# A change to a kernel

A Trainium2 kernel in raw Bass. Each change is traced through the code before it is run; then its result is given, and at the end why.

## The inputs

From the reference program:

~~~python
kernel_name = 'mk_dlrm_tower_d1_rec_r8_4579c4'
~~~

The reference program's inputs, by name, type and shape:

~~~text
dense_ctx: float32 [512, 16]
ids: int32 [512, 32]
tbl_0: float32 [12500, 256]
tbl_1: float32 [1250, 256]
tbl_2: float32 [1000, 256]
tbl_3: float32 [12500, 256]
tbl_4: float32 [1250, 256]
tbl_5: float32 [1000, 256]
tbl_6: float32 [12500, 256]
tbl_7: float32 [1250, 256]
tbl_8: float32 [1250, 256]
tbl_9: float32 [1000, 256]
tbl_10: float32 [1250, 256]
tbl_11: float32 [1250, 256]
tbl_12: float32 [1250, 256]
tbl_13: float32 [1000, 256]
tbl_14: float32 [1000, 256]
tbl_15: float32 [1250, 256]
tbl_16: float32 [1250, 256]
tbl_17: float32 [12500, 256]
tbl_18: float32 [12500, 256]
tbl_19: float32 [12500, 256]
tbl_20: float32 [1000, 256]
tbl_21: float32 [1000, 256]
tbl_22: float32 [1000, 256]
tbl_23: float32 [1250, 256]
tbl_24: float32 [1000, 256]
tbl_25: float32 [1250, 256]
tbl_26: float32 [1000, 256]
tbl_27: float32 [1250, 256]
tbl_28: float32 [1250, 256]
tbl_29: float32 [1000, 256]
tbl_30: float32 [1250, 256]
tbl_31: float32 [1000, 256]
W_top1: float32 [512, 512]
b_top1: float32 [512]
W_top2: float32 [512, 256]
b_top2: float32 [256]
W_top3: float32 [256, 1]
~~~

## The kernel

This version passes the check below. Lines that stand in the diff are not repeated here, as marked.

~~~python
import concourse.bass as bass
from concourse import mybir
from contextlib import ExitStack
FIELDS = 32
DIM = 256
BATCH = 512
CONTEXT = 16
HIDDEN1 = 512
HIDDEN2 = 256
P = 128
LANES = P // FIELDS
HALVES = DIM // P
BLOCK = P
GROUPS = BLOCK // LANES
BLOCKS = BATCH // BLOCK
PAIR = 2
PAIRS = GROUPS // PAIR
QUAD = 4
QUADS = GROUPS // QUAD
PER_QUAD = QUAD // PAIR
OCTET = 8
OCTETS = GROUPS // OCTET
PER_OCTET = OCTET // PAIR
COLS = FIELDS // (P // FIELDS)
# ... lines 25 to 35 stand in the diff
    int32 = mybir.dt.int32
    ALU = mybir.AluOpType
    ACT = mybir.ActivationFunctionType
    ctx = ExitStack()
    with ctx:
        def sb(name, shape, dt=fp32):
            return ctx.enter_context(nc.sbuf_tensor(name, shape, dt))
        def ps(name, shape):
            return ctx.enter_context(nc.psum_tensor(name, shape, fp32))
        def sem(name):
            return ctx.enter_context(nc.semaphore(name))
        ids_sb = sb("ids_sb", [P, 1 + BLOCKS * GROUPS], int32)
        rows_now = [sb(f"rows_now{half}", [P, REFILL], int32) for half in range(2)]
# ... lines 49 to 57 stand in the diff
        w3_sb = sb("w3_sb", [P, N2])
        b1_sb = sb("b1_sb", [P, N1])
        b2_sb = sb("b2_sb", [P, N2])
        context_sb = sb("context_sb", [CONTEXT, BATCH])
        fold = sb("fold", [P, PART])
        parts = [sb(f"parts{i}", [P, 2, NARROW]) for i in range(2)]
        h1 = sb("h1", [P, N1, BLOCK])
        h2 = sb("h2", [P, N2, BLOCK])
        y = sb("y", [1, BATCH])
# ... lines 67 to 78 stand in the diff
        ident_set = sem("ident_set")
        gathered = [sem(f"gathered{s}") for s in range(GROUPS)]
        w1_in = sem("w1_in")
        w1c_in = sem("w1c_in")
        w2_in = sem("w2_in")
        w3_in = sem("w3_in")
        b1_in = sem("b1_in")
        b2_in = sem("b2_in")
        context_in = sem("context_in")
        transposed = sem("transposed")
        rounded = sem("rounded")
        rest_set = sem("rest_set")
# ... lines 91 to 100 stand in the diff
        y_done = sem("y_done")
# ... lines 102 to 108 stand in the diff
        stored = sem("stored")
        block = ctx.enter_context(nc.Block())
        @block.sync
        def _(sp):
            sp.dma_start(ids_sb[:, :], ids).then_inc(ids_in, 16)
            sp.dma_start(b1_sb[:, :], b1).then_inc(b1_in, 16)
            sp.dma_start(b2_sb[:, :], b2).then_inc(b2_in, 16)
            sp.dma_start(w3_sb[:, :], w3).then_inc(w3_in, 16)
            sp.dma_start(context_sb[:, :], context_t).then_inc(context_in, 16)
            sp.dma_start(w1c_sb[:, :], w1c).then_inc(w1c_in, 16)
            for i in range(W1_LOADS):
                sp.wait_ge(gathered[PAIR * (i + 1)], 16)
                planes = slice(i * COLS // W1_LOADS, (i + 1) * COLS // W1_LOADS)
                sp.dma_start(w1_sb[:, planes, :], w1[:, planes, :]).then_inc(w1_in, 16)
            sp.wait_ge(gathered[PAIR * (W1_LOADS + 1)], 16)
            sp.dma_start(w2_sb[:, :, :], w2.rearrange("(k p) m -> p k m", p=P)).then_inc(w2_in, 16)
            sp.wait_ge(y_copied, BLOCKS)
            sp.dma_start(out, y[:, :]).then_inc(stored, 16)
            sp.wait_ge(stored, 16)
        @block.gpsimd
        def _(pool):
            def gather(s):
                pool.indirect_dma_start(
                    emb[:, s, :], None, tables,
                    bass.IndirectOffsetOnAxis(ap=rows_now[s // REFILL][:, s % REFILL:s % REFILL + 1], axis=0),
                ).then_inc(gathered[s], 16)
            pool.memset(ident[:, :], 0.0).then_inc(ident_zero, 1)
            pool.wait_ge(ident_zero, 1)
            pool.affine_select(out=ident[:, :], in_=ident[:, :], compare_op=ALU.not_equal, fill=1.0,
                               base=0, pattern=[[-1, P]], channel_multiplier=1).then_inc(ident_set, 1)
            for s in range(GROUPS):
                if s % REFILL == 0:
                    pool.wait_ge(refilled[s // REFILL], 1)
                gather(s)
            with pool.Fori(1, BLOCKS) as t:
                for s in range(GROUPS):
                    if s % REFILL == 0:
                        pool.wait_ge(refilled[s // REFILL], t + 1)
                    if s % PAIR == 0:
                        pool.wait_ge(transposed, PAIRS * t + (s // PAIR + 1 - PAIRS))
# ... lines 149 to 167 stand in the diff
                for g in range(PAIR):
                    pe.wait_ge(gathered[PAIR * k + g], 16 * t + 16)
                    if g == 0 and not (first and k < 2):
                        pe.wait_ge(rest_set, PAIRS * t + (k - 1))
                    for h in range(HALVES):
                        done = nc.tensor.transpose(turned_ps[k % 2][:, g, h, :],
                                                   emb[:, PAIR * k + g, h * P:(h + 1) * P], ident[:, :])
                done.then_inc(transposed, 1)
            def dots(k, t, first_block=False):
                q, first = divmod(PAIR * k, QUAD)
                pe.wait_ge(rest_set, PAIRS * t + (k + 1))
                if first == 0 and not (first_block and q < 2):
                    pe.wait_ge(z_set, QUADS * t + (q - 1))
                for g in range(PAIR):
                    for h in range(HALVES):
                        parts_of_x = split[:, k % SPLIT_BUFS, g, h, :, :]
# ... lines 184 to 235 stand in the diff
                        done = nc.tensor.matmul(parts_ps[i][c * PART:(c + 1) * PART, :],
                                                z[:, j, q * PART:(q + 1) * PART],
                                                w1_sb[:, j, i * NARROW:(i + 1) * NARROW],
# ... lines 239 to 316 stand in the diff
            def columns(at):
                return slice(at, at + REFILL) if isinstance(at, int) else bass.ds(at, REFILL)
# ... lines 319 to 346 stand in the diff
                relu(h2[:, 0, :], h2_ps[0], b2_sb[:, 0:1]).then_inc(h2_dve, 1)
# ... lines 348 to 384 stand in the diff
            dve.wait_ge(ident_set, 1)
            nc.vector.tensor_reduce(fold[:, :], ident[:, :].rearrange("p (c s) -> p s c", c=PARTS),
                                    mybir.AxisListType.X, ALU.add).then_inc(fold_set, 1)
            dve.wait_ge(b1_in, 16)
            dve.wait_ge(b2_in, 16)
# ... lines 390 to 423 stand in the diff
                if not (first and q < 2):
                    act.wait_ge(z_set, QUADS * t + (q - 1))
                for lane in range(LANES):
                    of_lane = slice(lane * FIELDS, (lane + 1) * FIELDS)
# ... lines 428 to 465 stand in the diff
    i, j = np.triu_indices(FIELDS, k=1)
    at[(j // COLS) * FIELDS + i, j % COLS] = np.arange(len(i))
    at[(i // COLS) * FIELDS + j, i % COLS] = np.arange(len(i))
    return at
def kernel(**inputs):
    import numpy as np
    import concourse.bacc as bacc
    from concourse.bass_utils import run_bass_kernel_spmd
    tables = [np.asarray(inputs[f"tbl_{f}"]) for f in range(FIELDS)]
    first_row = np.concatenate([[0], np.cumsum([t.shape[0] for t in tables])[:-1]]).astype(np.int32)
    ids = np.asarray(inputs["ids"]).reshape(BLOCKS, OCTETS, LANES, OCTET, FIELDS)
    w1 = np.asarray(inputs["W_top1"])
    at = _pair_rows()
    w1_planes = np.zeros((P, COLS, HIDDEN1), w1.dtype)
    w1_planes[at >= 0] = w1[at[at >= 0]]
    arrays = {
        "ids": np.concatenate([np.tile(first_row, LANES).reshape(P, 1),
                               ids.transpose(2, 4, 0, 1, 3).reshape(P, BLOCKS * GROUPS)], axis=1),
        "tables": np.concatenate(tables, axis=0),
        "context_t": np.ascontiguousarray(np.asarray(inputs["dense_ctx"]).T),
        "w1": w1_planes,
        "w1c": np.ascontiguousarray(w1[-CONTEXT:]),
        "b1": np.ascontiguousarray(np.asarray(inputs["b_top1"]).reshape(N1, P).T),
        "w2": np.asarray(inputs["W_top2"]),
        "b2": np.ascontiguousarray(np.asarray(inputs["b_top2"]).reshape(N2, P).T),
        "w3": np.ascontiguousarray(np.asarray(inputs["W_top3"]).reshape(N2, P).T),
    }
    nc = bacc.Bacc("TRN2", target_bir_lowering=False, num_devices=1)
    args = [nc.dram_tensor(name, a.shape, mybir.dt.from_np(a.dtype), kind="ExternalInput").ap()
            for name, a in arrays.items()]
    out = nc.dram_tensor("y_out", (1, BATCH), mybir.dt.float32, kind="ExternalOutput").ap()
    dlrm_tower(nc, *args, out)
    r = run_bass_kernel_spmd(nc, [arrays], core_ids=[0])
    return r.results[0]["y_out"].reshape(BATCH, 1)
~~~

## The check

Each version is built for the chip and then run in the instruction-level simulator with its race detector on. The run must end, and the outputs must be finite and agree with the reference within bounds. A version can fail by a data race, a semaphore race, a deadlock, NaN or inf, wrong values, a read of memory that it has not written, or a refusal by the build. The simulator fills memory that was never written with NaN and refuses most reads of bytes that still belong to an earlier tile.

## Change 1, to the kernel above

~~~diff
--- before.py
+++ after.py
@@ -25,11 +25,11 @@
 N1 = HIDDEN1 // P
 N2 = HIDDEN2 // P
 SPLIT_BUFS = 4
-LAG = 2
 REFILL = GROUPS // 2
 PART = LANES * OCTET
 PARTS = P // PART
 NARROW = HIDDEN1 // 2
+FIRST_PARTS = PER_OCTET + 2
 W1_LOADS = 4
 def dlrm_tower(nc, ids, tables, context_t, w1, w1c, b1, w2, b2, w3, out):
     fp32 = mybir.dt.float32
@@ -49,9 +49,9 @@
         ident = sb("ident", [P, P])
         emb = sb("emb", [P, GROUPS, DIM])
         split = sb("split", [P, SPLIT_BUFS, PAIR, HALVES, 2, P], mybir.dt.float32r)
+        whole = sb("whole", [P, QUAD, HALVES, P])
         halved = sb("halved", [P, 2, QUAD, FIELDS])
         z = sb("z", [P, COLS, BLOCK])
-        z_before = sb("z_before", [P, COLS, BLOCK])
         w1_sb = sb("w1_sb", [P, COLS, HIDDEN1])
         w1c_sb = sb("w1c_sb", [CONTEXT, HIDDEN1])
         w2_sb = sb("w2_sb", [P, N1, HIDDEN2])
@@ -67,12 +67,11 @@
         turned_ps = [ps("turned_ps0", [P, PAIR, HALVES, P]), ps("turned_ps1", [P, PAIR, HALVES, P])]
         dots_ps = [ps(f"dots_ps{i}", [P, QUAD, 2, P]) for i in range(2)]
         tail_ps = [ps(f"tail_ps{i}", [P, 512]) for i in range(2)]
-        h1_ps = [tail_ps[n % 2][:, 0:BLOCK] for n in range(N1)]
+        parts_ps = [tail_ps[i][:, 0:NARROW] for i in range(2)]
+        folded_ps = [tail_ps[n // 2][:, NARROW + (n % 2) * PART:NARROW + (n % 2 + 1) * PART] for n in range(N1)]
+        late_folded_ps = [dots_ps[0][:, n, 0, 0:PART] for n in range(N1)]
         h2_ps = [tail_ps[m][:, 0:BLOCK] for m in range(N2)]
-        y_ps = tail_ps[0][0:1, BLOCK:2 * BLOCK]
-        parts_ps = [tail_ps[i][:, 0:NARROW] for i in range(2)]
-        folded_ps = [[dots_ps[q % 2][:, (n // 2) * (QUAD // 2) + n % 2, 0, 0:PART] for n in range(N1)]
-                     for q in range(OCTETS)]
+        y_ps = tail_ps[1][0:1, BLOCK:2 * BLOCK]
         ids_in = sem("ids_in")
         refilled = [sem("refilled0"), sem("refilled1")]
         ident_zero = sem("ident_zero")
@@ -91,10 +90,8 @@
         dotted = sem("dotted")
         halved_set = sem("halved_set")
         z_set = sem("z_set")
-        z_moved = sem("z_moved")
-        h1_done = sem("h1_done")
-        h1_dve = sem("h1_dve")
-        h1_act = sem("h1_act")
+        z_act = sem("z_act")
+        whole_set = sem("whole_set")
         h2_done = sem("h2_done")
         h2_dve = sem("h2_dve")
         h2_act = sem("h2_act")
@@ -102,7 +99,7 @@
         fold_set = sem("fold_set")
         parts_done = sem("parts_done")
         parts_set = [sem(f"parts_set{i}") for i in range(2)]
-        folded = sem("folded")
+        folded = [sem(f"folded{i}") for i in range(2)]
         folded_dve = sem("folded_dve")
         folded_act = sem("folded_act")
         y_copied = sem("y_copied")
@@ -149,19 +146,28 @@
                     if s % PAIR == 0:
                         pool.nop(nofuse=True)
                     gather(s)
-        def relu_step(k, last):
-            n, rest = (k - 4, 0) if last else divmod(k - 6, 2)
-            return n if 0 <= n < N1 and rest == 0 else None
-        def quad_step(k):
-            q, rest = divmod(k - LAG + 1, PER_QUAD)
-            return q - 1 if rest == 0 and q >= 1 else None
+        LAYER2 = FIRST_PARTS - 1
+        OUTPUT = LAYER2 + PER_OCTET
+        def octet_due(k, offset):
+            q, rest = divmod(k - FIRST_PARTS - offset, PER_OCTET)
+            return (None, None) if rest else (q % OCTETS, 1 if q < 0 else 0)
+        def due(k, offset, first, last):
+            q, back = octet_due(k, offset)
+            if q is None or k == PAIRS or (first and back) or (last and not back and q >= 2):
+                return []
+            return [(q, back)]
         def samples(t):
             return slice(t * BLOCK, (t + 1) * BLOCK) if isinstance(t, int) else bass.ds(t * BLOCK, BLOCK)
-        def octet_step(k, copy_parts, relu_folded):
-            if k in (12, 14):
-                copy_parts((k - 12) // 2)
-            if k in (13, 15):
-                relu_folded((k - 13) // 2)
+        def spread_whole(halve, lanes):
+            octet, place = divmod((QUADS - 1) * QUAD, OCTET)
+            for lane in lanes:
+                at_z = octet * PART + lane * OCTET + place
+                for c in range(P // FIELDS):
+                    at = lane * FIELDS + c * COLS
+                    dst = z[c * FIELDS:(c + 1) * FIELDS, :, at_z:at_z + QUAD]
+                    done = halve(dst.rearrange("p j g -> p g j"),
+                                 dots_ps[(QUADS - 1) % 2][lane * FIELDS:(lane + 1) * FIELDS, :, 0, at:at + COLS])
+            return done
         @block.tensor
         def _(pe):
             def transposes(k, t, first=False):
@@ -184,52 +190,24 @@
                         done = nc.tensor.matmul(dots_ps[q % 2][:, first + g, :, :], parts_of_x[:, 0, :],
                                                 parts_of_x, start=(h == 0), stop=(h == HALVES - 1))
                 done.then_inc(dotted, 1)
-            def first_layer(n, terms, before):
-                if n == 0 and 0 in terms:
-                    pe.wait_ge(z_moved, before + 1)
-                    pe.wait_ge(w1c_in, 16)
-                    pe.wait_ge(w1_in, 16 * W1_LOADS)
-                    pe.wait_ge(context_in, 16)
-                if n >= 2 and 0 in terms:
-                    pe.wait_ge((h1_dve, h1_act)[n % 2], N1 // 2 * before + n // 2)
-                for term in terms:
-                    if term < COLS:
-                        nc.tensor.matmul(h1_ps[n], w1_sb[:, term, n * P:(n + 1) * P], z_before[:, term, :],
-                                         start=(term == 0), stop=False)
-                    else:
-                        nc.tensor.matmul(h1_ps[n], w1c_sb[:, n * P:(n + 1) * P], context_sb[:, samples(before)],
-                                         start=False, stop=True).then_inc(h1_done, 1)
-            def second_layer(m):
-                pe.wait_ge(w2_in, 16)
-                for n in range(N1):
-                    done = nc.tensor.matmul(h2_ps[m], w2_sb[:, n, m * P:(m + 1) * P], h1[:, n, :],
-                                            start=(n == 0), stop=(n == N1 - 1))
-                done.then_inc(h2_done, 1)
-            def output(of):
-                pe.wait_ge(w3_in, 16)
-                for m in range(N2):
-                    pe.wait_ge((h2_dve, h2_act)[m], of + 1)
-                    done = nc.tensor.matmul(y_ps, w3_sb[:, m:m + 1], h2[:, m, :],
-                                            start=(m == 0), stop=(m == N2 - 1))
-                done.then_inc(y_done, 1)
-            def layers_step(k, t):
-                if 4 <= k < 4 + 2 * N1:
-                    n, half = divmod(k - 4, 2)
-                    first_layer(n, range(half * COLS // 2, COLS // 2 + half * (COLS // 2 + 1)), t - 1)
-                if k == 13:
-                    pe.wait_ge(h1_dve, N1 // 2 * t)
-                    pe.wait_ge(h1_act, N1 // 2 * t)
-                if k in (13, 14):
-                    second_layer(k - 13)
-                if k == 15:
-                    output(t - 1)
-            def octet_parts(q, i, t):
-                pe.wait_ge(z_set, QUADS * t + (QUADS // OCTETS) * (q + 1))
-                if q:
-                    pe.wait_ge(parts_set[i], q)
-                elif i == 0:
+            def whole_dots(groups):
+                for g in groups:
+                    for h in range(HALVES):
+                        x = whole[:, g, h, :]
+                        done = nc.tensor.matmul(dots_ps[(QUADS - 1) % 2][:, g, 0, :], x, x,
+                                                start=(h == 0), stop=(h == HALVES - 1))
+                return done
+            def octet_parts(q, i, t, first=False, elsewhere=False):
+                if i == 0:
+                    pe.wait_ge(z_set, QUADS * t + (QUADS // OCTETS) * (q + 1))
+                if not (first and q == 0):
+                    pe.wait_ge(parts_set[i], OCTETS * t + q)
+                    if not elsewhere:
+                        pe.wait_ge((folded_dve, folded_act)[i], OCTETS * t + q)
+                if q == 0 and not first:
+                    pe.wait_ge((h2_dve, h2_act)[i], t)
+                if q == 1 and i == 1 and not first:
                     pe.wait_ge(y_copied, t)
-                at = t * BLOCK + q * PART
                 for jj in range(COLS // PARTS):
                     for c in range(PARTS):
                         j = c * (COLS // PARTS) + jj
@@ -239,78 +217,97 @@
                                                 start=(jj == 0), stop=(jj == COLS // PARTS - 1))
                     for c in range(PARTS if jj == 0 else 0):
                         units = NARROW // PARTS
+                        at = t * BLOCK + q * PART
                         nc.tensor.matmul(parts_ps[i][c * PART:(c + 1) * PART, c * units:(c + 1) * units],
-                                         context_sb[:, at:at + PART],
+                                         context_sb[:, slice(at, at + PART) if isinstance(t, int) else bass.ds(at, PART)],
                                          w1c_sb[:, i * NARROW + c * units:i * NARROW + (c + 1) * units],
                                          start=False, stop=False, skip_group_check=True)
                 done.then_inc(parts_done, 1)
-            def octet_fold(q, t):
-                pe.wait_ge(fold_set, 1)
-                pe.wait_ge(z_set, QUADS * t + (q + 5))
-                if q >= 2:
-                    pe.wait_ge(folded_dve, q - 1)
-                    pe.wait_ge(folded_act, q - 1)
-                for n in range(N1):
-                    i, first = divmod(n * P, NARROW)
-                    if first == 0:
-                        pe.wait_ge(parts_set[i], q + 1)
-                    done = nc.tensor.matmul(folded_ps[q][n], parts[i][:, q % 2, first:first + P], fold[:, :],
+            def octet_fold(q, i, t, to=folded_ps):
+                pe.wait_ge(parts_set[i], OCTETS * t + (q + 1))
+                for n in range(i * N1 // 2, (i + 1) * N1 // 2):
+                    done = nc.tensor.matmul(to[n], parts[i][:, q % 2, n % 2 * P:(n % 2 + 1) * P], fold[:, :],
                                             start=True, stop=True)
-                    if first + P == NARROW:
-                        done.then_inc(folded, 1)
-            def last_step(k, t):
-                if 3 <= k < 3 + N1:
-                    first_layer(k - 3, range(COLS + 1), t - 1)
-                if k == 8:
-                    pe.wait_ge(h1_dve, N1 // 2 * t)
-                    pe.wait_ge(h1_act, N1 // 2 * t)
-                if k in (8, 9):
-                    second_layer(k - 8)
-                if k == 10:
-                    output(t - 1)
-                if k in (11, 13):
-                    octet_parts((k - 11) // 2, 0, t)
-                    octet_parts((k - 11) // 2, 1, t)
-                if k in (12, 14):
-                    octet_fold((k - 12) // 2, t)
-            def last_dots(k, t):
-                if k in (12, 14):
-                    pe.wait_ge(folded_dve, (k - 10) // 2)
-                    pe.wait_ge(folded_act, (k - 10) // 2)
-                dots(k, t)
+                done.then_inc(folded[i], 1)
+            def second_layer(of):
+                pe.wait_ge(folded_dve, OCTETS * of + OCTETS)
+                for m in range(N2):
+                    for n in range(N1):
+                        if m == 0 and n == N1 // 2:
+                            pe.wait_ge(folded_act, OCTETS * of + OCTETS)
+                        done = nc.tensor.matmul(h2_ps[m], w2_sb[:, n, m * P:(m + 1) * P], h1[:, n, :],
+                                                start=(n == 0), stop=(n == N1 - 1))
+                    done.then_inc(h2_done, 1)
+            def output(of):
+                for m in range(N2):
+                    pe.wait_ge((h2_dve, h2_act)[m], of + 1)
+                    done = nc.tensor.matmul(y_ps, w3_sb[:, m:m + 1], h2[:, m, :],
+                                            start=(m == 0), stop=(m == N2 - 1))
+                done.then_inc(y_done, 1)
+            def block_of(t, steps=PAIRS, first=False, last=False):
+                for k in range(steps):
+                    transposes(k, t, first)
+                    if k:
+                        dots(k - 1, t, first)
+                    elif not first:
+                        dots(PAIRS - 1, t - 1)
+                    if first and k == FIRST_PARTS:
+                        pe.wait_ge(fold_set, 1)
+                        pe.wait_ge(w1_in, 16 * W1_LOADS)
+                        pe.wait_ge(w1c_in, 16)
+                        pe.wait_ge(context_in, 16)
+                    for q, back in due(k, 0, first, last):
+                        octet_parts(q, 0, t - back, first)
+                    for q, back in due(k, 1, first, last):
+                        octet_parts(q, 1, t - back, first)
+                        octet_fold(q, 0, t - back)
+                    for q, back in due(k, 2, first, last):
+                        octet_fold(q, 1, t - back)
+                    if k == LAYER2 and not first:
+                        second_layer(t - 1)
+                    if k == OUTPUT and not first:
+                        pe.wait_ge(folded_act, OCTETS * t + 1)
+                        output(t - 1)
+            def whole_transposes(g, bank):
+                for h in range(HALVES):
+                    done = nc.tensor.transpose(turned_ps[bank][:, g % PAIR, h, :],
+                                               emb[:, GROUPS - QUAD + g, h * P:(h + 1) * P], ident[:, :])
+                done.then_inc(transposed, 1)
             pe.wait_ge(ident_set, 1)
-            for k in range(PAIRS):
-                transposes(k, 0, first=True)
-                if k >= LAG:
-                    dots(k - LAG, 0, first_block=True)
+            block_of(0, first=True)
+            pe.wait_ge(w2_in, 16)
+            pe.wait_ge(w3_in, 16)
             with pe.Fori(1, BLOCKS - 1) as t:
-                for k in range(PAIRS):
-                    transposes(k, t)
-                    if k < LAG:
-                        dots(k - LAG + PAIRS, t - 1)
-                    else:
-                        dots(k - LAG, t)
-                    layers_step(k, t)
+                block_of(t)
             t = BLOCKS - 1
-            for k in range(PAIRS):
-                transposes(k, t)
-                if k < LAG:
-                    dots(k - LAG + PAIRS, t - 1)
-                else:
-                    last_dots(k - LAG, t)
-                last_step(k, t)
-            last_dots(PAIRS - 2, t)
+            block_of(t, PAIRS - 3, last=True)
+            transposes(PAIRS - 3, t)
+            dots(PAIRS - 4, t)
             octet_parts(2, 0, t)
-            last_dots(PAIRS - 1, t)
+            transposes(PAIRS - 2, t)
+            dots(PAIRS - 3, t)
+            pe.wait_ge(gathered[GROUPS - 2], 16 * BLOCKS)
+            pe.wait_ge(rest_set, PAIRS * t + (PAIRS - 2))
+            whole_transposes(2, 1)
+            pe.wait_ge(whole_set, 1)
+            pe.wait_ge(z_set, QUADS * BLOCKS - 2)
+            whole_dots((0, 1)).then_inc(dotted, 1)
+            pe.wait_ge(gathered[GROUPS - 1], 16 * BLOCKS)
+            whole_transposes(3, 0)
+            pe.wait_ge(whole_set, 2)
+            whole_dots((2,))
+            pe.wait_ge(whole_set, 3)
+            whole_dots((3,)).then_inc(dotted, 1)
             octet_parts(2, 1, t)
-            octet_parts(3, 0, t)
-            octet_parts(3, 1, t)
-            octet_fold(2, t)
-            octet_fold(3, t)
-            pe.wait_ge(folded_dve, OCTETS)
-            pe.wait_ge(folded_act, OCTETS)
-            for m in range(N2):
-                second_layer(m)
+            pe.wait_ge(z_set, QUADS * BLOCKS - 1)
+            octet_fold(2, 0, t, late_folded_ps)
+            pe.wait_ge(z_act, 1)
+            octet_parts(3, 0, t, elsewhere=True)
+            octet_parts(3, 1, t, elsewhere=True)
+            octet_fold(2, 1, t, late_folded_ps)
+            octet_fold(3, 0, t)
+            octet_fold(3, 1, t)
+            second_layer(t)
             output(t)
         @block.vector
         def _(dve):
@@ -319,28 +316,34 @@
             def refill(half, at):
                 nc.vector.tensor_scalar(rows_now[half][:, :], ids_sb[:, at], ids_sb[:, 0:1], None,
                                         ALU.add).then_inc(refilled[half], 1)
-            def spread(q, t):
-                dve.wait_ge(halved_set, QUADS * t + (q + 1))
+            def spread(q, t, lanes, first=False):
                 octet, place = divmod(q * QUAD, OCTET)
-                for lane in range(LANES):
-                    first = octet * PART + lane * OCTET + place
+                if 0 in lanes:
+                    dve.wait_ge(halved_set, QUADS * t + (q + 1))
+                    if place == 0 and not first:
+                        dve.wait_ge(parts_done, 2 * OCTETS * t + (2 * (octet + 1) - 2 * OCTETS))
+                for lane in lanes:
+                    at_z = octet * PART + lane * OCTET + place
                     for c in range(P // FIELDS):
                         at = lane * FIELDS + c * COLS
                         of_lane = slice(lane * FIELDS, (lane + 1) * FIELDS)
-                        dst = z[c * FIELDS:(c + 1) * FIELDS, :, first:first + QUAD]
+                        dst = z[c * FIELDS:(c + 1) * FIELDS, :, at_z:at_z + QUAD]
                         done = nc.vector.tensor_tensor(dst.rearrange("p j g -> p g j"),
                                                        dots_ps[q % 2][of_lane, :, 1, at:at + COLS],
                                                        halved[of_lane, q % 2, :, c * COLS:(c + 1) * COLS], ALU.add)
-                done.then_inc(z_set, 1)
+                if LANES - 1 in lanes:
+                    done.then_inc(z_set, 1)
             def relu(dst, src, bias):
                 return nc.vector.tensor_scalar(dst, src, bias, 0.0, ALU.add, ALU.max)
-            def copy_parts(q):
-                dve.wait_ge(parts_done, 2 * q + 1)
+            def copy_parts(q, t):
+                dve.wait_ge(parts_done, 2 * OCTETS * t + (2 * q + 1))
                 nc.vector.tensor_copy(parts[0][:, q % 2, :], parts_ps[0]).then_inc(parts_set[0], 1)
-            def relu_folded(q):
-                dve.wait_ge(folded, 2 * q + 1)
+            def relu_folded(q, t, first=False, src=folded_ps):
+                dve.wait_ge(folded[0], OCTETS * t + (q + 1))
+                if q == 0 and not first:
+                    dve.wait_ge(h2_done, N2 * t)
                 for n in range(N1 // 2):
-                    done = relu(h1[:, n, q * PART:(q + 1) * PART], folded_ps[q][n], b1_sb[:, n:n + 1])
+                    done = relu(h1[:, n, q * PART:(q + 1) * PART], src[n], b1_sb[:, n:n + 1])
                 done.then_inc(folded_dve, 1)
             def relu_second(t):
                 dve.wait_ge(h2_done, N2 * t + 1)
@@ -348,37 +351,36 @@
             def copy_y(t):
                 dve.wait_ge(y_done, t + 1)
                 nc.vector.tensor_copy(y[:, samples(t)], y_ps).then_inc(y_copied, 1)
-            def layers_step(k, t, last):
-                n = relu_step(k, last)
-                if n is not None and n % 2 == 0:
-                    dve.wait_ge(h1_done, N1 * (t - 1) + (n + 1))
-                    relu(h1[:, n, :], h1_ps[n], b1_sb[:, n:n + 1]).then_inc(h1_dve, 1)
-                if k == (9 if last else 14):
+            def layers_step(k, t, first, last):
+                for q, back in due(k, 1, first, last):
+                    copy_parts(q, t - back)
+                for q, back in due(k, 2, first, last):
+                    relu_folded(q, t - back, first)
+                if k == LAYER2 + 1 and not first:
                     relu_second(t - 1)
-                if k == (11 if last else PAIRS):
+                if k == OUTPUT + 1 and not first:
                     copy_y(t - 1)
-            def block_of(t, first=False, last=False):
-                for k in range(PAIRS + 1):
+            def block_of(t, steps=PAIRS, first=False, last=False):
+                for k in range(steps):
                     if k == PAIRS // 2 + 1 and not last:
                         refill(0, columns(t * GROUPS + (1 + GROUPS)))
-                    if k == PAIRS and not last:
+                    layers_step(k, t, first, last)
+                    dve.wait_ge(rounded, PAIRS * t + (k + 1))
+                    parts_of_x = split[:, k % SPLIT_BUFS, :, :, :, :]
+                    nc.vector.tensor_tensor(parts_of_x[:, :, :, 1, :], turned_ps[k % 2][:, :, :, :],
+                                            parts_of_x[:, :, :, 0, :].bitcast(fp32),
+                                            ALU.subtract).then_inc(rest_set, 1)
+                    if k == PAIRS - 1 and not last:
                         refill(1, columns(t * GROUPS + (1 + GROUPS + REFILL)))
-                    if not first:
-                        layers_step(k, t, last)
-                    if last:
-                        octet_step(k, copy_parts, relu_folded)
-                    if k < PAIRS:
-                        dve.wait_ge(rounded, PAIRS * t + (k + 1))
-                        parts_of_x = split[:, k % SPLIT_BUFS, :, :, :, :]
-                        nc.vector.tensor_tensor(parts_of_x[:, :, :, 1, :], turned_ps[k % 2][:, :, :, :],
-                                                parts_of_x[:, :, :, 0, :].bitcast(fp32),
-                                                ALU.subtract).then_inc(rest_set, 1)
-                    if k == LAG - 1 and not first:
-                        spread(QUADS - 1, t - 1)
-                    if quad_step(k) == 0 and not first:
-                        dve.wait_ge(z_moved, t)
-                    if quad_step(k) is not None:
-                        spread(quad_step(k), t)
+                    q, second = divmod(k - PER_QUAD, PER_QUAD)
+                    lanes = range(second * LANES // 2, (second + 1) * LANES // 2)
+                    if last and k == steps - 2:
+                        lanes = range(LANES)
+                    if q >= 0:
+                        if not (last and k == steps - 1):
+                            spread(q, t, lanes, first)
+                    elif not first:
+                        spread(QUADS - 1, t - 1, lanes, first)
             dve.wait_ge(ids_in, 16)
             refill(0, columns(1))
             refill(1, columns(1 + REFILL))
@@ -390,34 +392,41 @@
             block_of(0, first=True)
             with dve.Fori(1, BLOCKS - 1) as t:
                 block_of(t)
-            block_of(BLOCKS - 1, last=True)
-            spread(QUADS - 1, BLOCKS - 1)
-            copy_parts(3)
-            relu_folded(2)
-            relu_folded(3)
-            relu_second(BLOCKS - 1)
-            copy_y(BLOCKS - 1)
+            t = BLOCKS - 1
+            block_of(t, PAIRS - 2, last=True)
+            copy_parts(2, t)
+            spread(QUADS - 2, t, range(LANES))
+            dve.wait_ge(dotted, PAIRS * BLOCKS)
+            spread_whole(lambda dst, src: nc.vector.tensor_scalar(dst, src, 0.5, None, ALU.mult),
+                         range(LANES // 2)).then_inc(z_set, 1)
+            relu_folded(2, t, src=late_folded_ps)
+            copy_parts(3, t)
+            relu_folded(3, t)
+            relu_second(t)
+            copy_y(t)
         @block.scalar
         def _(act):
             def relu(dst, src, bias):
                 return nc.scalar.activation(dst, src, ACT.Relu, bias=bias)
-            def copy_parts(q, i=1):
-                act.wait_ge(parts_done, 2 * q + i + 1)
-                nc.scalar.copy(parts[i][:, q % 2, :], parts_ps[i]).then_inc(parts_set[i], 1)
-            def relu_folded(q):
-                act.wait_ge(folded, 2 * q + 2)
+            def copy_parts(q, t):
+                act.wait_ge(parts_done, 2 * OCTETS * t + (2 * q + 2))
+                nc.scalar.copy(parts[1][:, q % 2, :], parts_ps[1]).then_inc(parts_set[1], 1)
+            def relu_folded(q, t, first=False, src=folded_ps):
+                act.wait_ge(folded[1], OCTETS * t + (q + 1))
+                if q == 0 and not first:
+                    act.wait_ge(h2_done, N2 * t)
                 for n in range(N1 // 2, N1):
-                    done = relu(h1[:, n, q * PART:(q + 1) * PART], folded_ps[q][n], b1_sb[:, n:n + 1])
+                    done = relu(h1[:, n, q * PART:(q + 1) * PART], src[n], b1_sb[:, n:n + 1])
                 done.then_inc(folded_act, 1)
             def relu_second(t):
                 act.wait_ge(h2_done, N2 * t + 2)
                 relu(h2[:, 1, :], h2_ps[1], b2_sb[:, 1:2]).then_inc(h2_act, 1)
-            def layers_step(k, t, last):
-                n = relu_step(k, last)
-                if n is not None and n % 2 == 1:
-                    act.wait_ge(h1_done, N1 * (t - 1) + (n + 1))
-                    relu(h1[:, n, :], h1_ps[n], b1_sb[:, n:n + 1]).then_inc(h1_act, 1)
-                if k == (10 if last else 15):
+            def layers_step(k, t, first, last):
+                for q, back in due(k, 2, first, last):
+                    copy_parts(q, t - back)
+                for q, back in due(k, 3, first, last):
+                    relu_folded(q, t - back, first)
+                if k == LAYER2 + 1 and not first:
                     relu_second(t - 1)
             def halve(q, t, first=False):
                 act.wait_ge(dotted, PAIRS * t + PER_QUAD * (q + 1))
@@ -428,38 +437,43 @@
                     done = nc.scalar.activation(halved[of_lane, q % 2, :, :], dots_ps[q % 2][of_lane, :, 0, of_lane],
                                                 ACT.Copy, scale=0.5)
                 done.then_inc(halved_set, 1)
-            def block_of(t, first=False, last=False):
-                for k in range(PAIRS + 1):
-                    if not first:
-                        layers_step(k, t, last)
-                    if last:
-                        octet_step(k, copy_parts, relu_folded)
-                    if k < PAIRS:
-                        act.wait_ge(transposed, PAIRS * t + (k + 1))
-                        if k >= SPLIT_BUFS:
-                            act.wait_ge(dotted, PAIRS * t + (k - SPLIT_BUFS + 1))
-                        nc.scalar.copy(split[:, k % SPLIT_BUFS, :, :, 0, :], turned_ps[k % 2][:, :, :, :])\
-                            .then_inc(rounded, 1)
-                    if k == LAG - 1 and not first:
-                        halve(QUADS - 1, t - 1)
-                    if k == LAG and not first:
-                        act.wait_ge(z_set, QUADS * t)
-                        nc.scalar.copy(z_before[:, :, :], z[:, :, :]).then_inc(z_moved, 1)
-                    if quad_step(k) is not None:
-                        halve(quad_step(k), t, first)
+            def block_of(t, steps=PAIRS, first=False, last=False):
+                for k in range(steps):
+                    layers_step(k, t, first, last)
+                    act.wait_ge(transposed, PAIRS * t + (k + 1))
+                    if not (first and k < SPLIT_BUFS):
+                        act.wait_ge(dotted, PAIRS * t + (k - SPLIT_BUFS + 1))
+                    nc.scalar.copy(split[:, k % SPLIT_BUFS, :, :, 0, :], turned_ps[k % 2][:, :, :, :])\
+                        .then_inc(rounded, 1)
+                    if k % PER_QUAD == 0:
+                        if k:
+                            halve(k // PER_QUAD - 1, t, first)
+                        elif not first:
+                            halve(QUADS - 1, t - 1)
+            def copy_whole(groups, bank, count):
+                act.wait_ge(transposed, count)
+                at = groups[0] % PAIR
+                nc.scalar.copy(whole[:, groups[0]:groups[0] + len(groups), :, :],
+                               turned_ps[bank][:, at:at + len(groups), :, :]).then_inc(whole_set, 1)
             act.wait_ge(b1_in, 16)
             act.wait_ge(b2_in, 16)
             block_of(0, first=True)
             with act.Fori(1, BLOCKS - 1) as t:
                 block_of(t)
-            block_of(BLOCKS - 1, last=True)
-            copy_parts(2, 0)
-            halve(QUADS - 1, BLOCKS - 1)
-            copy_parts(2, 1)
-            copy_parts(3, 1)
-            relu_folded(2)
-            relu_folded(3)
-            relu_second(BLOCKS - 1)
+            t = BLOCKS - 1
+            block_of(t, PAIRS - 2, last=True)
+            copy_whole((0, 1), 0, PAIRS * BLOCKS - 1)
+            halve(QUADS - 2, t)
+            copy_whole((2,), 1, PAIRS * BLOCKS)
+            copy_whole((3,), 0, PAIRS * BLOCKS + 1)
+            act.wait_ge(dotted, PAIRS * BLOCKS)
+            spread_whole(lambda dst, src: nc.scalar.activation(dst, src, ACT.Copy, scale=0.5),
+                         range(LANES // 2, LANES)).then_inc(z_act, 1)
+            copy_parts(2, t)
+            copy_parts(3, t)
+            relu_folded(2, t, src=late_folded_ps)
+            relu_folded(3, t)
+            relu_second(t)
 def _pair_rows():
     import numpy as np
     at = -np.ones((P, COLS), np.int64)
~~~

### Trace

1. Hunks in order.
- Constants: `LAG` goes. `FIRST_PARTS` = 6, `PART` 32, `PARTS` 4, `NARROW` 256.
- SBUF: `whole` is new and `z_before` goes.
- PSUM: `parts_ps[i]` and `h2_ps[m]` stay in `tail_ps`. `folded_ps` moves to columns 256.. of `tail_ps[n // 2]`, `late_folded_ps` is in `dots_ps[0]`, and `y_ps` moves from `tail_ps[0]` to `tail_ps[1][0:1, 128:256]`.
- Semaphores: `z_moved` and the `h1_*` ones go. `z_act` and `whole_set` are new, and `folded` becomes two.
- Helpers: `due` and `spread_whole` are new.
- PE: all blocks now use parts and folds, with a whole-fp32 tail for quad 7.
- DVE and ACT: matching schedules, with spread split over two steps.

2. PSUM and schedule. `turned_ps` takes 2 banks, `dots_ps` 4 (groups 0,1 and 2,3 of each tensor in separate banks), and `tail_ps` 2, for a total of 8. `due(k, 0)` gives (3, back) at k=2, then q=0,1,2 at 6, 10, 14. Offset 1 gives 3, 7, 11, 15. Offset 2 gives (2, back) at 0, (3, back) at 4, then 8 and 12. Offset 3 gives 1, 5, 9, 13. `LAYER2` = 5, `OUTPUT` = 9.

3. First block, can it stall? PE k=6 waits `z_set` >= 2, and DVE finishes quad 1 at k=5. DVE k=7 copies `parts[0]`, and the PE k=7 fold waits for that copy. ACT k=8 waits `parts_done` >= 2 from PE k=7. PE k=8 folds half 1, and ACT k=9 relus it. Each of these waits points to an earlier step or to an earlier point of the same step, and `first` suppresses the absent previous block.

4. Middle block t=1. Spread of quad 7 of block 0 falls at k=0,1 and brings `z_set` to 8, which is what PE k=2 asks (8*0+8). `dots(0, 1)` asks `z_set` >= 7, so quad 6 has left `dots_ps[0]`. Is z overwritten too early without `z_before`? `spread` waits `parts_done >= 8*t + 2*(octet+1) - 8`; for octet 0 at t=1 that is 2, both parts of octet 0 in block 0. For octet 3 it is 8, raised at PE k=3, and DVE asks at k=14. This closes.

5. Shared banks in the loop. In `tail_ps[0]`, parts wait for `parts_set[0]` and `folded_dve`, the fold waits for the copy, and layer 2 waits `folded_dve >= 4*of+4`. In `tail_ps[1]`, the wait on `folded_act` comes in m=0, before m=1 writes. `octet_parts(0, 1)` waits `h2_act`, and `octet_parts(1, 1)` waits `y_copied`. The skill page on PSUM says a start clears written bits over the bank on the quadrants it writes, but within each quadrant of a bank each group is complete before another starts. Context terms land in quadrants and columns already set by their own group.

6. In-loop output. `pe.wait_ge(folded_act, OCTETS * t + 1)` stands before `output(t-1)`. ACT raises it in its k=9 relu, after its k=6 `relu_second(t - 1)`. So all ACT reads of `tail_ps[1]`, h2 and folded alike, are over before `y_ps` is written. That closes the loop case.

7. h1 and parts reuse. `relu_folded` with q=0 waits `h2_done >= 2*t`, so layer 2 has read h1. A copy into `parts[i][:, q % 2]` follows the relu of q-1 on the same engine, hence the fold of q-2 is over.

8. Last block, t=3. DVE spreads all lanes of quad 5 at k=12, and k=13 skips, giving `z_set` = 30. Parts (2,0) ask 30. PE transposes pair 14 (`transposed` = 63), then group 30 (64) and group 31 (65). ACT's copies ask 63, 64 and 65. `whole_transposes(2, 1)` waits `rest_set` >= 62, so bank 1 is free. `whole_set` >= 1 frees `turned_ps[0]` before group 31. `dotted` goes 62, 63, 64, and both spreading engines ask 64. All four slots of `whole` are written before their dots.

9. Values from `spread_whole`. Halving the full product fills both symmetric positions, and `_pair_rows` puts the weight at both, so the sum is one full product. DVE reads partitions 0-63 and ACT 64-127 of `dots_ps[1]`. These are different quadrants, which the Trainium skill's PSUM page allows at once. Their z columns are disjoint, and PE waits `z_act` and `z_set` >= 32.

10. Late folds. PE waits `z_set` >= 31, so quad 6 is out of `dots_ps[0]`. Half 0 uses its first bank and half 1 its second, so the DVE read and PE write there do not meet. Parts (3,0) need `parts_set[0]` >= 15, raised by DVE's copy of octet 2. Parts (3,1) need `parts_set[1]` >= 15, raised by ACT after `z_act`. No cycle is present.

11. Final `second_layer(3)`. `folded_dve` >= 16, then `folded_act` >= 16, free both tail banks. m=0 writes `tail_ps[0]` and m=1 writes `tail_ps[1][:, 0:128]`; `h2_done` reaches 7 and then 8.

12. Final `output(3)`: does its first matmul wait for ACT to leave `tail_ps[1]`? For m=0 the only wait is `h2_dve` >= 4. DVE raises that after reading `h2_ps[0]` in the other bank, and it needs only `h2_done` >= 7. The matmul then writes `y_ps`, partition 0 of `tail_ps[1]`. ACT's `relu_second(3)` starts at `h2_done` >= 8 and reads `h2_ps[1]`, all partitions of the same `tail_ps[1]`. The wait on `h2_act` >= 4 comes only at m=1, after the m=0 matmul has been issued. The `folded_act` >= 16 already passed is raised before ACT's `relu_second`, so it does not cover this read. Unlike step 6, no later ACT signal stands before this call.

13. Does timing keep them apart? DVE's one relu can run during the four fp32 matmuls of m=1. So `h2_dve` is probably up when m=1 ends, and PE goes straight to `y_ps` just as ACT begins its read. Bytes are disjoint (columns 0-127 against 128-255), but the skill's PSUM page states that two engines on one bank and quadrant collide whatever the address. The old `y_ps` sat in `tail_ps[0]`, whose reader was exactly the one `h2_dve` covers.

14. Weighing. Counts, waits and numeric layout close, and no cycle or unwritten read was found. One fault remains: the last block's first output matmul against ACT's read of `h2_ps[1]`, unordered in bank `tail_ps[1]`, quadrant 0. It depends on the detector working by bank. The forecast is a data race by PSUM bank conflict.

Verdict before the run: it fails with a data race (chance of passing: 24 in 100).

### Result

The version was refused by the build.

~~~text
AssertionError: a register-held lhsT / LDWEIGHTS address is not supported with float32 operands
  line 171, in dlrm_tower: @block.tensor
  line 281, in _: block_of(t)
  line 260, in block_of: octet_parts(q, 0, t - back, first)
  line 221, in octet_parts: nc.tensor.matmul(parts_ps[i][c * PART:(c + 1) * PART, c * units:(c + 1) * units],
~~~

## Trying a fix

The build refuses a float32 stationary operand whose address sits in a register. The trace of lines runs `block_of(t)`, `octet_parts`, then the context matmul. Inside `pe.Fori`, `t` is not an int, so the change's `bass.ds(at, PART)` makes `context_sb` a register-held lhsT; before, parts ran only at an int `t`. The repair here takes context as the moving operand, as the old `first_layer` had it. `octet_fold` gives units on partitions and samples on columns, so `w1c_sb[:, n * P:(n + 1) * P]` can be a static lhsT there, added once per fold. A staging copy would add an SBUF tile and a copy in each block. Printed PE lines show no other register-held lhsT. Step 12's separate fault is also mended: final `output(t)` gets a wait on `h2_act` before it touches `tail_ps[1]`.

~~~diff
--- before.py
+++ after.py
@@ -216,17 +216,14 @@
                                                 w1_sb[:, j, i * NARROW:(i + 1) * NARROW],
                                                 start=(jj == 0), stop=(jj == COLS // PARTS - 1))
-                    for c in range(PARTS if jj == 0 else 0):
-                        units = NARROW // PARTS
-                        at = t * BLOCK + q * PART
-                        nc.tensor.matmul(parts_ps[i][c * PART:(c + 1) * PART, c * units:(c + 1) * units],
-                                         context_sb[:, slice(at, at + PART) if isinstance(t, int) else bass.ds(at, PART)],
-                                         w1c_sb[:, i * NARROW + c * units:i * NARROW + (c + 1) * units],
-                                         start=False, stop=False, skip_group_check=True)
                 done.then_inc(parts_done, 1)
             def octet_fold(q, i, t, to=folded_ps):
                 pe.wait_ge(parts_set[i], OCTETS * t + (q + 1))
+                at = t * BLOCK + q * PART
+                of_octet = slice(at, at + PART) if isinstance(t, int) else bass.ds(at, PART)
                 for n in range(i * N1 // 2, (i + 1) * N1 // 2):
-                    done = nc.tensor.matmul(to[n], parts[i][:, q % 2, n % 2 * P:(n % 2 + 1) * P], fold[:, :],
-                                            start=True, stop=True)
+                    nc.tensor.matmul(to[n], parts[i][:, q % 2, n % 2 * P:(n % 2 + 1) * P], fold[:, :],
+                                     start=True, stop=False)
+                    done = nc.tensor.matmul(to[n], w1c_sb[:, n * P:(n + 1) * P], context_sb[:, of_octet],
+                                            start=False, stop=True)
                 done.then_inc(folded[i], 1)
             def second_layer(of):
@@ -309,4 +306,5 @@
             octet_fold(3, 1, t)
             second_layer(t)
+            pe.wait_ge(h2_act, BLOCKS)
             output(t)
         @block.vector
~~~

Every printed float32 lhsT now has a fixed address. Each context product has shape 128 by 32 and joins its fold before the next start in that bank, so sums and bits hold. `folded[i]` still rises once, on the last matmul. The new `h2_act` wait asks 4, which ACT raises after `h2_done` 8, so no cycle. The risk is a fault in the new tail that the build refusal hid; counts recounted there close. Chance of passing: 80 in 100.

The patched version passed the check.

The run confirms that the build accepts the context product with static `w1c_sb` as lhsT, and that the values hold; the patched version was not run on a chip. The patch cures the fault. It gives up adding context inside `octet_parts`. The `h2_act` wait was not tested alone, so no run shows its need; it stops the last m=0 output matmul from overlapping ACT's relu. Putting `y_ps` back in `tail_ps[0]` would need another wait in the loop as well: `octet_parts(1, 0, ...)` would have to wait on `y_copied`.

## Why change 1 failed

The rule that decides the case comes from the build's message: with float32 operands the stationary address may not be held in a register, whereas the moving operand in the old `first_layer` had one. Two things protected the version before the change. Its `octet_parts` calls all had `t = BLOCKS - 1`, a Python integer, and inside the loop `first_layer` took the sliced `context_sb` as the moving operand.

On a chip. The build refuses this version, so no program exists and nothing reaches a chip.

The trace in hindsight. No step visited the operands of `octet_parts` under a register `t`. Step 5 mentions "Context terms" only for written bits, and step 14 closes everything else without an operand check. Its "One fault remains" is therefore false, and so is its forecast of a data race, since the build stopped first. The diff shows `bass.ds(at, PART)` in the lhsT position.

Step 12's conflict on `tail_ps[1]` follows from the printed waits and the skill's bank × quadrant rule, but no run tested it: the failing version was never built, and the patched version already has the `h2_act` wait.

Step 7 is too wide: in the tail, ACT runs `copy_parts(3, t)` before `relu_folded(2, ...)`. Slot 1 is still free, because `relu_folded(1, ...)` ran earlier in the last block.

To carry over. When a matmul helper that ran only with Python integers is moved into a `Fori` body, work out each operand's address with the register index. Check a float32 lhsT separately from the moving operand, since this builder refuses a register-held address there.
